# A change to a kernel

A Trainium2 kernel in raw Bass. Each change is traced through the code before it is run; then its result is given, and at the end why.

## The inputs

The reference program's inputs, by name, type and shape:

~~~text
x: float32 [8, 128, 128]
cond_8: float32 [8, 8]
L0_cond_W_base: float32 [128, 128]
L0_cond_b_base: float32 [128]
L0_cond_As: float32 [8, 16, 128]
L0_cond_Bs: float32 [8, 128, 16]
L0_ffn_router_w: float32 [8, 128]
L0_ffn_w1: float32 [8, 512, 128]
L0_ffn_b1: float32 [8, 512]
L0_ffn_w2: float32 [8, 128, 512]
L0_ffn_b2: float32 [8, 128]
L1_cond_W_up: float32 [8, 256, 128]
L1_cond_b_up: float32 [8, 256]
L1_cond_W_gate: float32 [8, 256, 128]
L1_cond_b_gate: float32 [8, 256]
L1_cond_W_down: float32 [8, 128, 256]
L1_cond_b_down: float32 [8, 128]
L1_ffn_Wg: float32 [128, 8]
L1_ffn_W1: float32 [8, 128, 512]
L1_ffn_b1: float32 [8, 512]
L1_ffn_W2: float32 [8, 512, 128]
L1_ffn_b2: float32 [8, 128]
~~~

## The kernel

This version passes the check below. Parts that the changes do not touch are left out, as marked.

~~~python
from contextlib import ExitStack
import numpy as np
import concourse.bass as bass
from concourse import mybir
P = 128
T, C = 1024, 128
NC = T // P
E = 8
R = 16
F = 512
NF = F // P
FW = F + NF
H = 256
K = 2
LORA_SCALE = 32.0 / R
RING = 4
WB_RING = 4
NB = K * T // P
NPAIR = NB + E - 1
CAP = 256
NH = CAP // P
ROW = C + E
SPARSE = 7
SPREADS = 4
PLANES = 5
DENSE = E - SPARSE
NJ = P // E
DIGITS = [2.0 ** -(5 + 4 * s) for s in range(6)]
STEPS = len(DIGITS)
NEG = -3.0e38
F32 = mybir.dt.float32
BF16 = mybir.dt.bfloat16
I32 = mybir.dt.int32
I16 = mybir.dt.int16
U32 = mybir.dt.uint32
# ... lines 36 to 42 stand in the diff
    _AT[_name] = (_n, _n + _w)
    _n += _w
CONSTS = _n
BO, RT, CR, WB, LA, BB = 0, P, P + E, P + 2 * E, 2 * P + 2 * E, 3 * P + 2 * E
FIRST = BB + 1
B2R, C2R, CNR = 0, E * C, 2 * E * C
ROWS = CNR + NC * E
WU, WG, WD, BU, BG, BD = 0, H, 2 * H, 3 * H, 3 * H + 2, 3 * H + 4
CW = 3 * H + 5
def constants():
    t = np.zeros((P, CONSTS), np.float32)
    p = np.arange(P)
# ... lines 55 to 61 stand in the diff
    put("pcol", NC * p[:, None] + T * np.arange(K)[None, :])
    held = np.arange(NC * E) % E
    _n = NC * E
    a, b = _AT["lt"]
    t[:_n, a:b] = held[:, None] < held[None, :]
    a, b = _AT["le"]
    t[:_n, a:b] = held[:, None] <= np.arange(E)[None, :]
    put("slotj", P * np.arange(NPAIR)[None, :] + p[:, None])
    k, c = np.meshgrid(np.arange(K), np.arange(NC), indexing="ij")
    put("dval", c.reshape(1, -1))
    put("cval", np.arange(NC)[None, :])
    put("prow", NC * p[:, None])
    put("same", p[:, None] // NJ == p[None, :] // NJ)
    put("coarse", (p[:, None] % NJ + 1 + NJ * np.arange(2)[None, :]) * DIGITS[0])
    put("steps", (p[:, None] % NJ + 1) * np.array(DIGITS)[None, :])
    put("below", DIGITS[-1] / 2 - (p[:, None] % NJ + 1) * np.array(DIGITS)[None, :])
    return t
def adaln_moe(nc, xT, x, first, second, rows, w1, w2, cond_w, gate_w, v1, c1, v2, consts, out):
    with ExitStack() as ctx:
        def sb(name, shape, dt=F32):
            return ctx.enter_context(nc.sbuf_tensor(name, shape, dt))
        def sem(name):
            return ctx.enter_context(nc.semaphore(name))
        rows0 = nc.dram_tensor("rows0", (T, C), F32).ap()
        rows1 = nc.dram_tensor("rows1", (T, ROW), F32).ap()
        picked = nc.dram_tensor("picked", (K * T, C), F32).ap()
        plane = [nc.dram_tensor(f"plane{e}", (T, C), F32).ap() for e in range(PLANES)]
        bank = [ctx.enter_context(nc.psum_tensor(f"bank{i}", [P, 512], F32)) for i in range(8)]
        xT_sb = sb("xT_sb", [P, T])
# ... lines 91 to 95 left out
        wb_sb = first_sb[:, WB:WB + C]
        a_sb = first_sb[:, LA:LA + C]
        bb_sb = first_sb[:, BB:BB + 1]
        b_sb = sb("b_sb", [P, C])
        w1_sb = sb("w1_sb", [P, E * FW])
        w2_sb = sb("w2_sb", [P, E * NF * C])
        b2_sb = sb("b2_sb", [P, E * C])
        cw_sb = sb("cw_sb", [P, NC, CW])
        gw_sb = sb("gw_sb", [P, P])
        v1_sb = sb("v1_sb", [P, E, F])
        c1_sb = sb("c1_sb", [P, E * NF])
        v2_sb = sb("v2_sb", [P, E, NF, C])
        c2b_sb = sb("c2b_sb", [P, E, C])
        cst = sb("cst", [P, CONSTS])
        crow_sb = sb("crow_sb", [1, NC * E])
        crow = crow_sb[:].rearrange("p (b e) -> p b e", e=E)
# ... lines 112 to 117 stand in the diff
        held = sb("held", [P, 1], BF16)
        ones = sb("ones", [P, P], BF16)
        same = sb("same", [P, P], BF16)
        cr2 = sb("cr2", [P, NC])
        m1s = sb("m1s", [P, NC, E])
        gmat = sb("gmat", [P, 2, NC, E])
        bsc = sb("bsc", [P, T])
        w_eff = sb("w_eff", [P, T])
        c_tok = sb("c_tok", [P, NC, C])
        lg = sb("lg", [P, NC, E])
        lg2 = sb("lg2", [P, NC, E])
        eq = sb("eq", [P, NC, E])
        top = sb("top", [P, K, NC])
        mr = sb("mr", [P, NC])
        sel = sb("sel", [P, K, NC, E])
# ... lines 133 to 137 left out
        pairc = sb("pairc", [P, NPAIR, E])
        pairx = sb("pairx", [P, NPAIR])
        pairs_ = sb("pairs_", [P, NPAIR])
        paire = sb("paire", [P, NPAIR])
        pairm = sb("pairm", [P, NPAIR])
        exi = sb("exi", [1, NPAIR], I32)
        psel = sb("psel", [P, K, NC, E])
        posk = sb("posk", [P, K * NC], I16)
        blk = sb("blk", [P, K * NC], I16)
        loc = sb("loc", [P, K * NC], I16)
        slot1h = sb("slot1h", [P, P, K * NC], BF16)
        blk1h = sb("blk1h", [P, K * NC, NB], BF16)
        blkv = sb("blkv", [P, K * NC, 2, NB], BF16)
        sidx = sb("sidx", [P, NB], I32)
        gidx = sb("gidx", [P, NB], I32)
# ... lines 153 to 157 left out
        wt = sb("wt", [P, K, NC])
# ... lines 159 to 161 left out
        w1_now = sb("w1_now", [P, WB_RING, FW])
        hT = sb("hT", [P, 2, F])
        y0 = sb("y0", [P, 3 * NC, C])
        yt = sb("yt", [P, 2, C])
        got = sb("got", [P, K, NC, C])
        xa = bsc[:].rearrange("p (c d) -> p c d", c=NC)
        cols0 = w2_sb[:, 3 * T:4 * T].bitcast(BF16).rearrange("p (s i) -> p s i", i=K * NC)
        cols1 = xT_sb[:].bitcast(BF16).rearrange("p (s i) -> p s i", i=K * NC)
        pick0 = [got[:, k] for k in range(K)]
# ... lines 171 to 173 left out
        iota_t = y0[:, NC:NC + NC // 2].rearrange("p c d -> p (c d)").bitcast(I16)
        spread_lo = y0[:, 2 * NC:3 * NC].rearrange("p c d -> p (c d)").bitcast(BF16)
        spread_hi = hT[:].rearrange("p r f -> p (r f)").bitcast(BF16)
# ... lines 177 to 180 left out
        part = [(w1_sb, w2_sb)[e // 4][:, T * (e % 4):T * (e % 4) + T] for e in range(PLANES)]
        x1 = c_tok
# ... lines 183 to 211 left out
        posi = sb("posi", [P, NC * E], I16)
        half = sb("half", [P, NC * E], I16)
        loc1 = sb("loc1", [P, E, NC], I16)
        one1 = slot1h[:].rearrange("p s i -> p (s i)").rearrange("p (r s c) -> p r s c", r=2, c=NC)
        hlf1h = sb("hlf1h", [P, NC * E, NH], BF16)
        hlfv = sb("hlfv", [P, NC, E, 2, NH], BF16)
        idx1 = sb("idx1", [P, E * NH], I32)
        xg = sb("xg", [P, E * NH, ROW])
        xsT = xg[:].rearrange("p i r -> p (i r)")[:, 0:NB * P]
        xgT = sb("xgT", [P, 2, CAP])
        h1T = sb("h1T", [P, 2, NF, CAP])
        gb = sb("gb", [P, 2, NH, C])
        Y1_RING = NC // NH
        y1 = x_sb[:].rearrange("p (r h) c -> p r h c", h=NH)
        in_first, in_xT, in_const, in_second, in_w1, in_w2, in_x, in_cw = (sem(n) for n in (
            "in_first", "in_xT", "in_const", "in_second", "in_w1", "in_w2", "in_x", "in_cw"))
        in_gw, in_v, in_crow, in_b2, in_c2b = sem("in_gw"), sem("in_v"), sem("in_crow"), sem("in_b2"), sem("in_c2b")
# ... lines 229 to 234 stand in the diff
        bsc_ready, w_summed, w_eff_ready, cols_ready = (sem(n) for n in (
            "bsc_ready", "w_summed", "w_eff_ready", "cols_ready"))
        pick0_ready = [sem("pick0_ready_0"), sem("pick0_ready_1")]
        hlf1h_ready, hlfv_ready = sem("hlf1h_ready"), [sem("hlfv_ready_0"), sem("hlfv_ready_1")]
        blk1h_ready, blkv_ready = sem("blk1h_ready"), [sem("blkv_ready_0"), sem("blkv_ready_1")]
        projected, c_tok_ready, rows0_written = sem("projected"), sem("c_tok_ready"), sem("rows0_written")
        mask_ready, prefix, onehots, slots = (sem(n) for n in ("mask_ready", "prefix", "onehots", "slots"))
        idx_ready, exi_ready, shift_ready, exp_ready = (sem(n) for n in (
            "idx_ready", "exi_ready", "shift_ready", "exp_ready"))
# ... lines 244 to 249 stand in the diff
        PIECES = [(0, 1), (1, 2), (2, 4), (4, NC)]
        got_in = [sem(f"got_in_{h}") for h in range(len(PIECES))]
        x1_ready, x1_turned, x1T_ready, upgate, silu_ready, hid_ready, down, dT_ready = (sem(n) for n in (
            "x1_ready", "x1_turned", "x1T_ready", "upgate", "silu_ready", "hid_ready", "down", "dT_ready"))
        d_turned, row_ready, logits1, tanh_ready, scT_ready, s_turned, sc_ready, rows1_written = (sem(n) for n in (
            "d_turned", "row_ready", "logits1", "tanh_ready", "scT_ready", "s_turned", "sc_ready", "rows1_written"))
        enough_ready, counted, tau_ready, tau_spread, gteq_ready, prefix1, onehot1, slots1, idx1_ready = (sem(n) for n in (
            "enough_ready", "counted", "tau_ready", "tau_spread", "gteq_ready", "prefix1", "onehot1", "slots1", "idx1_ready"))
        first_tau, rest_ready, below_ready, signs_counted = (sem(n) for n in (
            "first_tau", "rest_ready", "below_ready", "signs_counted"))
        gathered1 = [sem(f"gathered1_{e}") for e in range(E)]
        added = [sem(f"added_{e}") for e in range(E)]
        xg_turned, xgT_ready, h1_ready, h1T_ready, gb_ready, y1_kept, y1_sent = (sem(n) for n in (
            "xg_turned", "xgT_ready", "h1_ready", "h1T_ready", "gb_ready", "y1_kept", "y1_sent"))
        first_third, first_left, second_third, last_third = (sem(n) for n in (
            "first_third", "first_left", "second_third", "last_third"))
        zero_ready, zeroed, out_ready, out_done = sem("zero_ready"), sem("zeroed"), sem("out_ready"), sem("out_done")
        part_in = [sem(f"part_in_{e}") for e in range(PLANES)]
        rest_in = [sem(f"rest_in_{e}") for e in range(PLANES)]
        yd_kept = sem("yd_kept")
        iota_ready, spread_ready, summed = sem("iota_ready"), sem("spread_ready"), sem("summed")
        W1_EARLY, W2_EARLY = 5, 4
        GATHERS_AHEAD = SPARSE
        SCATTERS = NH * SPARSE - SPREADS
        SUM_BANKS = (5, 3)
        FIRST_OTHERS = [(0, 1), (1, SPARSE)]
        OUT_PIECES = [(0, 4), (4, 6), (6, NC)]
        CHUNKS = T // CAP
        HEAD = DENSE * CHUNKS
        UNITS = HEAD + SPARSE
        unit = [(True, SPARSE + d // CHUNKS, d % CHUNKS) for d in range(HEAD)] + [(False, e, 0) for e in range(SPARSE)]
        UP_BANKS = (2, 4, 5, 3)
        SCORE_BANKS = (0, 7)
# ... lines 283 to 288 stand in the diff
            return picked.rearrange("(k p c) d -> k p c d", k=K, c=NC)[k, :, c0:c1_]
        def plane_of(e, g):
            return plane[e].rearrange("(p c) d -> p (c d)", p=P)[:, 512 * g:512 * g + 512]
        block = ctx.enter_context(nc.Block())
        @block.sync
        def _(sp):
            def load(dst, src, s):
                sp.dma_start(dst, src).then_inc(s, 16)
            load(first_sb[:], first, in_first)
            load(xT_sb[:], xT, in_xT)
            load(cst[:], consts, in_const)
            load(b_sb[:], second, in_second)
            W1H, W2H = W1_EARLY * FW, W2_EARLY * NF * C
            load(w1_sb[:, 0:W1H], w1[:, 0:W1H], in_w1)
            load(w2_sb[:, 0:W2H], w2[:, 0:W2H], in_w2)
            load(b2_sb[:], rows[:, B2R:B2R + E * C].to_broadcast([P, E * C]), in_b2)
            for g, (c0, c1_) in enumerate(TOK_PIECES[:-1]):
                sp.wait_ge(c_tok_ready, g + 1)
                load(rows0_of(c0, c1_), c_tok[:, c0:c1_], rows0_written)
# ... lines 308 to 310 left out
            load(w1_sb[:, W1H:], w1[:, W1H:], in_w1_late)
# ... lines 312 to 316 left out
            for e in range(E):
# ... lines 318 to 320 left out
                load(v1_sb[:, e], v1[:, e * F:(e + 1) * F], in_v)
                load(v2_sb[:, e].rearrange("p f c -> p (f c)"), v2[:, e * NF * C:(e + 1) * NF * C], in_v)
            load(x_sb[:], x.rearrange("(c p) d -> p c d", p=P), in_x)
            load(c2b_sb[:].rearrange("p e c -> p (e c)"), rows[:, C2R:C2R + E * C].to_broadcast([P, E * C]), in_c2b)
            sp.wait_ge(scattered, NB * 16)
            for h, (c0, c1_) in enumerate(PIECES):
                load(got[:, 0, c0:c1_], picked_of(0, c0, c1_), got_in[h])
            sp.wait_ge(x1_ready, NC)
            sp.wait_ge(zero_ready, 1)
            for e in range(PLANES):
                load(plane[e].rearrange("(p r) d -> p (r d)", p=P), zero, zeroed)
            sp.wait_ge(row_ready, NC)
            sp.wait_ge(sc_ready, 2)
            load(rows1.rearrange("(p c) d -> p c d", p=P), row[:], rows1_written)
            for e in range(PLANES):
                sp.wait_ge(added[e], 16 * min(NH, SCATTERS - NH * e))
                for g in range(2):
                    load(part[e][:, 512 * g:512 * g + 512], plane_of(e, g), part_in[e] if g == 0 else rest_in[e])
            for g, (c0, c1_) in enumerate(OUT_PIECES):
                if g != 1:
                    sp.wait_ge(out_ready, g + 1)
                    load(out.rearrange("(c p) d -> p c d", p=P)[:, c0:c1_], x1[:, c0:c1_], out_done)
# ... lines 343 to 348 stand in the diff
            def rows_at(idx, i):
                return bass.IndirectOffsetOnAxis(ap=idx[:, i:i + 1].bitcast(U32), axis=0)
            def gather(b):
                if b >= RING:
                    pool.wait_ge(x_turned, b - RING + 1)
                pool.indirect_dma_start(out=xs[:, b % RING], out_offset=None, in_=rows0,
                                        in_offset=rows_at(gidx, b)).then_inc(gathered[b % RING], 16)
            def scatter(b):
                pool.wait_ge(y_kept, min(b + E, NPAIR))
                pool.indirect_dma_start(out=picked, out_offset=rows_at(sidx, b), in_=y0[:, b],
                                        in_offset=None).then_inc(scattered, 16)
            for b in range(1, NB):
                gather(b)
            pool.wait_ge(sidx_ready, 1)
            for b in range(NB):
# ... lines 364 to 366 left out
            pool.iota(iota_t, [[1, NC], [NC, P]], base=0, channel_multiplier=0,
                      allow_small_or_imprecise_dtypes=True).then_inc(iota_ready, 1)
# ... lines 369 to 379 left out
                                            in_offset=None).then_inc(added[e], 16)
            pool.wait_ge(hlf1h_ready, 1)
            for e0, e1 in FIRST_OTHERS:
                pool.tensor_tensor(hlfv[:, :, e0:e1, 1], hlf1h[:].rearrange("p (c e) h -> p c e h", e=E)[:, :, e0:e1],
                                   const("cval").unsqueeze(2).unsqueeze(3).to_broadcast([P, NC, e1 - e0, NH]),
                                   ALU.mult).then_inc(hlfv_ready[1], 1)
            pool.wait_ge(rows1_written, 16)
            for e in range(GATHERS_AHEAD):
                gather1(e)
            pool.wait_ge(zeroed, 16 * PLANES)
            for e in range(PLANES):
                add(e)
                if e + GATHERS_AHEAD < SPARSE:
# ... lines 393 to 399 stand in the diff
            pe.wait_ge(consts_ready, 1)
# ... lines 401 to 421 stand in the diff
            def project(g):
# ... lines 423 to 429 stand in the diff
                pe.matmul(out_ap[:, 0:NC * width], tri[:], m[:, 0:NC * width], start=True, stop=False)
                for d in range(1, NC):
                    pe.matmul(out_ap[:, d * width:NC * width], ones[:], m[:, 0:(NC - d) * width],
# ... lines 433 to 438 stand in the diff
            running_counts(bank[7][:, 0:NC * E], m0, E, last=False)
            pe.wait_ge(held_ready, 1)
# ... lines 441 to 449 stand in the diff
                pe.wait_ge(onehots, i // NC + 1)
                mm = pe.matmul(bank[1][:, 0:2 * NB], slot1h[:, :, i], blkv[:, i].rearrange("p v b -> p (v b)"),
# ... lines 452 to 458 stand in the diff
                        mm = pe.matmul(bank[4][:, 0:P], c_tok[:, c], pick0[k][:, c],
# ... lines 460 to 466 stand in the diff
                    pe.wait_ge(xsT_ready, b - 1)
                pe.transpose(bank[b % 2][:, 0:P], xs[:, b % RING], ident).then_inc(x_turned, 1)
# ... lines 469 to 484 stand in the diff
                mm.then_inc(h_ready, 1)
            def down0(j):
                e = expert[j]
                pe.wait_ge(hT_ready, j + 1)
                if j >= 2:
                    pe.wait_ge(yt_ready, j - 1)
                for f in range(NF):
                    mm = pe.matmul(bank[6 + j % 2][:, 0:C], hT[:, j % 2, P * f:P * f + P],
# ... lines 493 to 502 stand in the diff
                    if j < NPAIR:
                        load_expert(j)
                if j == 2:
                    pe.wait_ge(in_w2, 16)
                if j == 2 + W2_EARLY:
                    pe.wait_ge(in_w2_late, 16)
                if 0 <= j - 2 < NPAIR:
                    down0(j - 2)
            keep_warm(bank[0], 26)
            pe.wait_ge(in_cw, 16 * NC)
            def turn_x1(b):
                pe.wait_ge(x1_ready, b + 1)
                if b >= 1:
                    pe.wait_ge(x1T_ready, b)
                pe.transpose(bank[0][:, 0:P], x1[:, b], ident).then_inc(x1_turned, 1)
            def up_gate(b):
# ... lines 519 to 521 left out
                for m in range(4):
                    mm = pe.matmul(bank[2 + b % 2][:, P * m:P * m + P], cw_sb[:, b, P * m:P * m + P], x1T[:, b % 2],
                                   start=True, stop=True)
                mm.then_inc(upgate, 1)
            def down1(b):
# ... lines 527 to 529 left out
                for h in range(2):
                    mm = pe.matmul(bank[4 + b % 2][:, 0:P], cw_sb[:, b, WD + P * h:WD + P * h + P],
                                   hid[:, b % 2, h], start=(h == 0), stop=(h == 1))
                mm.then_inc(down, 1)
            def turn_d(b):
# ... lines 535 to 541 left out
                pe.transpose(bank[6][:, 0:P], dT[:, P * b:P * b + P], ident).then_inc(d_turned, 1)
            def up1(n, h, parts=(0, 1)):
# ... lines 544 to 550 left out
                for f in parts:
                    fc = 2 * h + f
                    mm = pe.matmul(bank[UP_BANKS[u % 4]][:, CAP * f:CAP * f + CAP], v1_sb[:, e, P * fc:P * fc + P],
                                   rows_in, start=True, stop=True)
                    if f == 1:
                        mm.then_inc(h1_ready, 1)
            pe.wait_ge(in_gw, 32)
            pe.wait_ge(in_v, 16 * 2 * E)
            for b in range(NC + 3):
                if b < NC:
                    turn_x1(b)
                if b == 0:
                    keep_warm(bank[7], 3)
# ... lines 564 to 571 left out
            def turn_scores(g):
                for c in range(4 * g, 4 * g + 4):
                    pe.wait_ge(scT_ready, c + 1)
                    mm = pe.transpose(bank[SCORE_BANKS[g]][:, P * (c % 4):P * (c % 4) + P], scT[:, P * c:P * c + P], ident)
                mm.then_inc(s_turned, 1)
            def count_experts(s):
                pe.wait_ge(enough_ready, s + 1)
                if s == 0:
                    for i in range(2):
                        mm = pe.matmul(bank[1][:, 0:1], same[:], coarse_enough[:, i:i + 1], start=(i == 0), stop=(i == 1))
                else:
                    mm = pe.matmul(bank[1][:, 0:1], same[:], enough[:], start=True, stop=True)
                mm.then_inc(counted, 1)
            def spread_tau():
                pe.wait_ge(tau_ready, 1)
                pe.transpose(bank[0][:, 0:P], tau[:].to_broadcast([P, P]), ident).then_inc(tau_spread, 1)
            def count_ahead():
# ... lines 589 to 591 left out
                for d in range(NC):
                    pe.matmul(at_out, ones[:], gteq[:, 0, d * E:(d + 1) * E].unsqueeze(1).to_broadcast([P, NC, E]),
# ... lines 594 to 596 left out
                pe.matmul(at_out, tri[:], gteq[:, 1], start=False, stop=True).then_inc(prefix1, 1)
            def find_slots(e):
# ... lines 599 to 604 left out
                for c in range(NC):
                    mm = pe.matmul(bank[1][:, 0:2 * NH], one1[:, e % 2, :, c],
                                   hlfv[:, c, e].rearrange("p v h -> p (v h)"), start=(c == 0), stop=(c == NC - 1))
                mm.then_inc(slots1, 1)
            def turn_xg(e):
# ... lines 610 to 612 left out
                for h in range(NH):
                    mm = pe.transpose(bank[0][:, P * h:P * h + P], xg[:, e * NH + h, 0:C], ident)
                mm.then_inc(xg_turned, 1)
            def down_e(n, h):
# ... lines 617 to 630 left out
                for f in range(NF):
                    mm = pe.matmul(bank[y_bank(n, h)][:, C * h:C * h + C], h1T[:, n % 2, f, P * h:P * h + P],
                                   v2_sb[:, e, f], start=(f == 0), stop=(f == NF - 1))
                mm.then_inc(y1_sent, 1)
            def down_both(n):
# ... lines 636 to 641 left out
                for g in range(2):
                    if g == 1:
                        pe.wait_ge(h1T_ready, 4 * n + 4)
                    for h in range(NH):
                        if g == 0 and NH * (n - HEAD) + h >= 3:
                            pe.wait_ge(y1_kept, NH * (n - HEAD) + h - 2)
                        for f in (2 * g, 2 * g + 1):
                            mm = pe.matmul(bank[y_bank(n, h)][:, C * h:C * h + C], h1T[:, n % 2, f, P * h:P * h + P],
                                           v2_sb[:, e, f], start=(f == 0), stop=(f == NF - 1))
                        if g == 1:
                            mm.then_inc(y1_sent, 1)
            def spread_out():
                for n in range(SPREADS):
                    pe.wait_ge(spread_ready, n + 1)
                    pe.wait_ge(last_third, n + 1)
                    for c in range(NC):
                        for k in range(3):
                            mm = pe.matmul(bank[SUM_BANKS[c // 4]][:, P * (c % 4):P * (c % 4) + P],
# ... lines 660 to 662 left out
                        if n == SPREADS - 1 and c % 4 == 3:
                            mm.then_inc(summed, 1)
# ... lines 665 to 710 left out
                    turn_xg(2)
                if n == UNITS - 1:
                    up1(n, 1)
                down_both(n - 1)
                if n < UNITS - 1:
                    up1(n, 1)
            for h in range(NH):
                down_e(UNITS - 1, h)
            spread_out()
        @block.scalar
        def _(act):
            act.dma_start(crow_sb[:], rows[:, CNR:CNR + NC * E]).then_inc(in_crow, 16)
            act.wait_ge(in_second, 16)
# ... lines 724 to 750 stand in the diff
            act.activation(scrap[:], bb_sb, ACT.Silu)
            act.activation(cols1, const("iota").unsqueeze(2).to_broadcast([P, P, K * NC]), ACT.Copy).then_inc(cols_ready, 1)
# ... lines 753 to 772 stand in the diff
            def take_x1(b):
                act.wait_ge(x1_turned, b + 1)
                if b >= 2:
                    act.wait_ge(upgate, b - 1)
                act.activation(x1T[:, b % 2], bank[0][:, 0:P], ACT.Copy).then_inc(x1T_ready, 1)
            def silu(b):
                act.wait_ge(upgate, b + 1)
                if b >= 2:
                    act.wait_ge(hid_ready, b - 1)
                for h in range(2):
                    ins = act.activation(su[:, b % 2, h], bank[2 + b % 2][:, P * h:P * h + P], ACT.Silu,
                                         bias=cw_sb[:, b, BU + h:BU + h + 1])
                ins.then_inc(silu_ready, 1)
            def take_d(b):
                act.wait_ge(down, b + 1)
                act.activation(dT[:, P * b:P * b + P], bank[4 + b % 2][:, 0:P], ACT.Identity,
                               bias=cw_sb[:, b, BD:BD + 1]).then_inc(dT_ready, 1)
            def take_row(b):
                act.wait_ge(d_turned, b + 1)
                act.activation(row[:, b, 0:C], bank[6][:, 0:P], ACT.Copy).then_inc(row_ready, 1)
# ... lines 793 to 807 left out
            def take_scores(g):
                act.wait_ge(s_turned, g + 1)
                first_of_each = bank[SCORE_BANKS[g]][:].rearrange("p (c e j) -> p c e j", c=4, j=NJ)[:, :, :, 0]
                act.activation(sc[:, 4 * g:4 * g + 4], first_of_each, ACT.Copy)
                act.activation(row[:, 4 * g:4 * g + 4, C:ROW], first_of_each, ACT.Copy).then_inc(sc_ready, 1)
            def take_xg(e):
# ... lines 814 to 816 left out
                act.activation(xgT[:, e % 2], bank[0][:, 0:CAP], ACT.Copy).then_inc(xgT_ready, 1)
            def gelu(n, h):
# ... lines 819 to 822 left out
                for f in range(2):
                    fc = 2 * h + f
                    act.activation(h1T[:, n % 2, fc], bank[UP_BANKS[(2 * n + h) % 4]][:, CAP * f:CAP * f + CAP],
                                   ACT.Gelu, bias=c1_sb[:, e * NF + fc:e * NF + fc + 1]).then_inc(h1T_ready, 1)
            def take_yd(n):
                _, e, q = unit[n]
                act.wait_ge(y1_sent, NH * n + NH)
                act.activation(yd[:, e - SPARSE, NH * q:NH * q + NH], bank[6 + n % 2][:, 0:NH * C], ACT.Copy).then_inc(yd_kept, 1)
            def count_signs(s):
                act.wait_ge(below_ready, s - 1)
                act.activation(reached[:, 0:SHARE], rest[:, 0:SHARE], ACT.Sign, bias=below[:], scale=-1.0,
# ... lines 834 to 837 left out
            act.activation(rest, scT, ACT.Identity, bias=tau[:], scale=-1.0).then_inc(rest_ready, 1)
# ... lines 839 to 851 left out
            for e0, e1 in FIRST_OTHERS:
                act.activation(hlfv[:, :, e0:e1, 0], hlf1h[:].rearrange("p (c e) h -> p c e h", e=E)[:, :, e0:e1], ACT.Identity,
                               scale=const("prow")).then_inc(hlfv_ready[0], 1)
# ... lines 855 to 872 left out
            def store(g):
                c0, c1_ = OUT_PIECES[g]
                act.wait_ge(out_ready, g + 1)
                act.dma_start(out.rearrange("(c p) d -> p c d", p=P)[:, c0:c1_], x1[:, c0:c1_]).then_inc(out_done, 16)
            for n in range(0, SPREADS, NH):
                for m in range(n, n + NH):
                    act.wait_ge(y1_kept, SCATTERS + m + 1)
                    act.activation(thirds[:, m, 0], y1_of(m), ACT.Copy).then_inc(first_third, 1)
                for m in range(n, n + NH):
                    act.wait_ge(first_left, m + 1)
                    act.activation(thirds[:, m, 1], left[:, m], ACT.Copy).then_inc(second_third, 1)
            store(1)
        @block.vector
        def _(v):
            done = [0]
            def link(ins):
                done[0] = done[0] + 1
                ins.then_inc(dve, 1)
                v.wait_ge(dve, done[0])
            def bc(ap, dim, n):
                return ap.unsqueeze(dim).to_broadcast([*ap.shape[:dim], n, *ap.shape[dim:]])
            def int_sum(out_ap, in_ap):
# ... lines 895 to 900 stand in the diff
            v.wait_ge(m1_ready, 1)
            v.tensor_tensor(m1s[:], bc(bank[0][:, 0:E], 1, NC), bc(cr2[:], 2, E), ALU.mult).then_inc(m1s_ready, 1)
            v.wait_ge(in_crow, 16)
            link(v.tensor_reduce(cmax[:], crow, AX.X, ALU.max))
            link(v.tensor_tensor(carg[:], crow, bc(cmax[:], 2, E), ALU.is_equal))
            v.wait_ge(g_ready, 1)
            v.tensor_copy(gmat[:].rearrange("p v b e -> p (v b e)"), bank[1][:, 0:2 * NC * E]).then_inc(gmat_ready, 1)
            v.wait_ge(in_const, 16)
            v.tensor_copy(tri[:], const("tri"))
            v.tensor_copy(same[:], const("same"))
            v.tensor_copy(iota[:], const("iota"))
            v.tensor_copy(ltle[:], cst[:, _AT["lt"][0]:_AT["le"][1]])
            link(v.tensor_tensor(carg[:], carg[:], bc(const("rev")[0:1], 1, NC), ALU.mult))
# ... lines 914 to 919 left out
            for k in range(K):
                src = (lg, lg2)[k]
                link(v.tensor_reduce(top[:, k], src[:], AX.X, ALU.max))
                link(v.tensor_tensor(eq[:], src[:], bc(top[:, k], 2, E), ALU.is_equal))
                link(v.tensor_tensor(eq[:], eq[:], bc(const("rev"), 1, NC), ALU.mult))
                link(v.tensor_reduce(mr[:], eq[:], AX.X, ALU.max))
                link(v.tensor_tensor(sel[:, k], eq[:], bc(mr[:], 2, E), ALU.is_equal))
# ... lines 927 to 935 left out
            link(v.tensor_tensor(psel[:], sel[:], bc(pos, 1, K), ALU.mult))
# ... lines 937 to 939 left out
            v.tensor_tensor(blk1h[:], bc(iota[:, 0:NB], 1, K * NC), bc(blk[:], 2, NB), ALU.is_equal).then_inc(blk1h_ready, 1)
            v.wait_ge(blk1h_ready, 1)
            v.tensor_tensor(blkv[:, :, 1], blk1h[:], bc(const("dval"), 2, NB), ALU.mult).then_inc(blkv_ready[1], 1)
            v.wait_ge(cols_ready, 1)
            for k in range(K):
                v.tensor_tensor(slot1h[:, :, NC * k:NC * k + NC], cols0[:, :, NC * k:NC * k + NC],
                                bc(loc[:, NC * k:NC * k + NC], 1, P), ALU.is_equal).then_inc(onehots, 1)
            def pick_block(k):
                v.tensor_tensor(pick0[k], bc(const("iota"), 1, NC), bc(posk[:, NC * k:NC * k + NC], 2, P),
                                ALU.is_equal).then_inc(pick0_ready[k], 1)
            pick_block(1)
            v.wait_ge(slots, 1)
            int_sum(sidx[:], bank[1][:, 0:2 * NB].rearrange("p (v b) -> p b v", v=2)).then_inc(sidx_ready, 1)
# ... lines 953 to 956 left out
            link(v.tensor_scalar(cl[:], cinc[:], float(K * T - 1), None, ALU.min))
            link(v.tensor_scalar(cb[:], cl[:], 7, None, ALU.logical_shift_right))
            link(v.tensor_tensor(passed[:], cb[:], const("iota")[:, 0:E], ALU.add))
            link(v.tensor_tensor(pairc[:], bc(passed[:], 1, NPAIR), bc(const("iota")[:, 0:NPAIR], 2, E), ALU.is_lt))
# ... lines 961 to 963 left out
            def load_expert(j):
                expert[j] = v.value_load(exi[0:1, j:j + 1], min_val=max(0, j - NB + 1), max_val=min(j, E - 1))
            def take_w1(j):
# ... lines 967 to 969 left out
                if j >= WB_RING:
                    v.wait_ge(hT_ready, j - WB_RING + 1)
                v.tensor_copy(w1_now[:, j % WB_RING], w1_sb[:, bass.ds(e * FW, FW)]).then_inc(w1_now_ready, 1)
            v.wait_ge(exi_ready, 1)
            v.wait_ge(in_w1, 16)
            for j in range(1, WB_RING - 1):
                load_expert(j)
                take_w1(j)
            load_expert(WB_RING - 1)
            link(v.scalar_tensor_tensor(pairs_[:], pairx[:], float(-P), const("slotj"), ALU.mult, ALU.add))
            link(v.tensor_tensor(pairc[:], bc(cinc[:], 1, NPAIR), bc(pairs_[:], 2, E), ALU.is_le))
            link(v.tensor_reduce(paire[:], pairc[:], AX.X, ALU.add))
            v.tensor_tensor(pairm[:], paire[:], pairx[:], ALU.is_equal).then_inc(pairm_ready, 1)
# ... lines 983 to 995 left out
            for j in range(NPAIR):
                n = j + WB_RING - 1
                if n < NPAIR:
                    take_w1(n)
                if n + 1 < NPAIR:
# ... lines 1001 to 1009 left out
            def add_first(c):
                for h, (c0, c1_) in enumerate(PIECES):
                    if c == c0:
# ... lines 1013 to 1017 left out
            def gate_up(b):
# ... lines 1019 to 1021 left out
                for h in range(2):
                    ins = v.scalar_tensor_tensor(hid[:, b % 2, h], bank[2 + b % 2][:, P * (2 + h):P * (3 + h)],
                                                 cw_sb[:, b, BG + h:BG + h + 1], su[:, b % 2, h], ALU.add, ALU.mult)
                ins.then_inc(hid_ready, 1)
            def score_batch(b):
# ... lines 1027 to 1030 left out
                for i in range(2):
                    v.tensor_scalar(reached[:, P * i:P * i + P], now, const("coarse")[:, i:i + 1], None, ALU.is_ge, ALU.add,
# ... lines 1033 to 1050 left out
            steps = const("steps")
            link(v.tensor_reduce(coarse_sum[:], coarse_n[:], AX.X, ALU.add))
            v.tensor_scalar(coarse_enough[:], coarse_sum[:], float(CAP), None, ALU.is_ge).then_inc(enough_ready, 1)
            v.wait_ge(cols_ready, 2)
# ... lines 1055 to 1059 left out
            for s in range(2, STEPS):
                v.wait_ge(counted, s)
                from_here = const("below")[:, 2:3] if s == 2 else ahead[:]
# ... lines 1063 to 1075 left out
                if s + 1 < STEPS:
                    link(v.tensor_tensor(ahead[:], found[:], const("below")[:, s + 1:s + 2], ALU.add))
# ... lines 1078 to 1087 left out
            ins = v.tensor_tensor(at, sc[:], bc(tau_all, 1, NC), ALU.is_equal)
            ins.then_inc(gteq_ready, 1)
# ... lines 1090 to 1100 left out
            v.tensor_tensor(hlf1h[:], bc(iota[:, 0:NH], 1, NC * E), bc(half[:], 2, NH), ALU.is_equal).then_inc(hlf1h_ready, 1)
            def place(e):
                if e >= 2:
                    v.wait_ge(slots1, e - 1)
                v.tensor_tensor(one1[:, e % 2], cols1[:, :, 0:NC], bc(loc1[:, e], 1, P),
                                ALU.is_equal).then_inc(onehot1, 1)
# ... lines 1107 to 1110 left out
            def spread_rows():
# ... lines 1112 to 1114 left out
                for n in range(SPREADS):
                    v.tensor_scalar(spread1h[n], iota_t, idx1f[:, n:n + 1], None, ALU.is_equal).then_inc(spread_ready, 1)
# ... lines 1117 to 1148 left out
            def take_dense(d, chunks):
                c0, c1_ = NH * chunks[0], NH * chunks[-1] + NH
                v.wait_ge(yd_kept, CHUNKS * d + chunks[-1] + 1)
                now = yd[:, d, c0:c1_]
                link(v.tensor_tensor(now, now, bc(c2b_sb[:, SPARSE + d], 1, c1_ - c0), ALU.add))
                for c in range(c0, c1_):
                    ins = add_dense(d, c, yd[:, d, c])
                link(ins)
# ... lines 1157 to 1179 left out
            for g, (c0, c1_) in enumerate(OUT_PIECES):
                v.wait_ge(summed, c0 // 4 + 1)
                o = C * (c0 % 4)
                v.tensor_tensor(acc[:, C * c0:C * c1_], acc[:, C * c0:C * c1_],
                                bank[SUM_BANKS[c0 // 4]][:, o:o + C * (c1_ - c0)], ALU.add).then_inc(out_ready, 1)
def kernel(x, cond_8, L0_cond_W_base, L0_cond_b_base, L0_cond_As, L0_cond_Bs, L0_ffn_router_w, L0_ffn_w1,
# ... lines 1186 to 1189 left out
    a = np.asarray
    table = constants()
    xf = a(x).reshape(T, C)
    parts = (P, E, F // P, C)
    cond_w = np.concatenate([
# ... lines 1195 to 1197 left out
        a(L1_cond_b_down).reshape(E, P, 1)], axis=2)
    laid_out = {
        "xT": xf.T,
        "x": xf,
        "first": np.concatenate([
            a(L0_cond_Bs).transpose(1, 0, 2).reshape(C, E * R), a(L0_ffn_router_w).T,
            np.repeat(a(cond_8).T, R, axis=0), a(L0_cond_W_base), a(L0_cond_As).reshape(E * R, C),
            a(L0_cond_b_base).reshape(C, 1)], axis=1),
        "second": a(L0_cond_Bs).transpose(0, 2, 1).reshape(E * R, C),
        "w1": np.concatenate([a(L0_ffn_w1).transpose(2, 0, 1), a(L0_ffn_b1).reshape(E, NF, P).transpose(2, 0, 1)],
                             axis=2).reshape(P, E * FW),
        "rows": np.concatenate([a(L0_ffn_b2).reshape(1, E * C), a(L1_ffn_b2).reshape(1, E * C),
                                a(cond_8).reshape(1, NC * E)], axis=1),
        "w2": a(L0_ffn_w2).transpose(2, 0, 1).reshape(NF, P, E, C).transpose(1, 2, 0, 3).reshape(P, E * NF * C),
        "cond_w": cond_w,
        "gate_w": np.repeat(a(L1_ffn_Wg), NJ, axis=1),
        "v1": a(L1_ffn_W1).transpose(1, 0, 2).reshape(C, E * F),
        "c1": a(L1_ffn_b1).reshape(E, NF, P).transpose(2, 0, 1).reshape(P, E * NF),
        "v2": a(L1_ffn_W2).reshape(E, NF, P, C).transpose(2, 0, 1, 3).reshape(P, E * NF * C),
# ... lines 1217 to 1220 left out
    for name in ("xT", "x", "first", "second", "rows", "w1", "w2", "cond_w", "gate_w", "v1", "c1", "v2", "consts"):
        v = laid_out[name]
        v = np.ascontiguousarray(v)
# ... lines 1224 to 1229 left out
~~~

## The check

Each version is built for the chip and then run in the instruction-level simulator with its race detector on. The run must end, and the outputs must be finite and agree with the reference within bounds. A version can fail by a data race, a semaphore race, a deadlock, NaN or inf, wrong values, a read of memory that it has not written, or a refusal by the build. The simulator fills memory that was never written with NaN and refuses most reads of bytes that still belong to an earlier tile. The race detector takes semaphore waits and drains, with what follows from them, as order. Queue order serves between TensorE's matmuls and transposes, except in the row-tile case below; on another engine it does not order a compute instruction's write after an earlier compute instruction's read, whatever the distance. It also counts as data races, when nothing orders them, two engines on one PSUM bank and 32-partition quadrant, reads included; two matmuls from different row tiles of one tiling mode into one bank and quadrant; and two Pool instructions in which different Q7 cores both read or both write the same 16 partitions, the cores being counted from each operand's start partition. A wait on an engine's compute instruction covers its earlier compute instructions. Most reads of SBUF or PSUM bytes last written under another tensor's name are refused, padding included.

## Change 1, to the kernel above

~~~diff
--- before.py
+++ after.py
@@ -36,7 +36,7 @@
 ALU = mybir.AluOpType
 ACT = mybir.ActivationFunctionType
 AX = mybir.AxisListType
-_WIDTHS = [("ident", P), ("tri", P), ("iota", P), ("rev", E), ("pcol", K), ("lt", NC * E), ("le", E),
+_WIDTHS = [("tri", P), ("iota", P), ("rev", E), ("pcol", K), ("lt", NC * E), ("le", E),
            ("slotj", NPAIR), ("dval", K * NC), ("cval", NC), ("prow", 1), ("same", P), ("coarse", 2), ("steps", STEPS), ("below", STEPS)]
 _AT, _n = {}, 0
 for _name, _w in _WIDTHS:
@@ -55,7 +55,6 @@
     def put(name, v):
         a, b = _AT[name]
         t[:, a:b] = v
-    put("ident", np.eye(P))
     put("tri", p[:, None] < p[None, :])
     put("iota", p[None, :])
     put("rev", E - np.arange(E)[None, :])
@@ -112,6 +111,8 @@
         def const(name):
             a, b = _AT[name]
             return cst[:, a:b]
+        diag = sb("diag", [P, P], I16)
+        ident_sb = sb("ident_sb", [P, P])
         tri = sb("tri", [P, P], BF16)
         iota = sb("iota", [P, P], BF16)
         ltle = sb("ltle", [P, NC * E + E], BF16)
@@ -229,6 +230,7 @@
         in_w1_late, in_w2_late = sem("in_w1_late"), sem("in_w2_late")
         dve = sem("dve_steps")
         consts_ready = sem("consts_ready")
+        diag_ready, ident_ready = sem("diag_ready"), sem("ident_ready")
         cexp_ready = sem("cexp_ready")
         cr2_ready, m1_ready, m1s_ready, g_ready, gmat_ready, logits = (sem(n) for n in (
             "cr2_ready", "m1_ready", "m1s_ready", "g_ready", "gmat_ready", "logits"))
@@ -244,6 +246,7 @@
         held_in, held_ready, sidx_ready, pairm_ready, y0_cleared, yt_ready = (sem(n) for n in (
             "held_in", "held_ready", "sidx_ready", "pairm_ready", "y0_cleared", "yt_ready"))
         gathered = [sem(f"gathered_{q}") for q in range(RING)]
+        h0_ready = sem("h0_ready")
         x_turned, xsT_ready, w1_now_ready, h_ready, hT_ready, y_ready, y_kept, scattered, xa_ready = (
             sem(n) for n in ("x_turned", "xsT_ready", "w1_now_ready", "h_ready", "hT_ready",
                              "y_ready", "y_kept", "scattered", "xa_ready"))
@@ -283,6 +286,7 @@
         def y_bank(n, h):
             return 6 + n % 2 if n < HEAD else (6, 7, 1)[(NH * (n - HEAD) + h) % 3]
         TOK_PIECES = [(0, 4), (4, 6), (6, NC)]
+        TOK_BANKS = (5, 6, 1)
         def rows0_of(c0, c1_):
             return rows0.rearrange("(p c) d -> p c d", p=P)[:, c0:c1_]
         def picked_of(k, c0, c1_):
@@ -343,6 +347,8 @@
             sp.wait_ge(out_done, 16 * len(OUT_PIECES))
         @block.gpsimd
         def _(pool):
+            pool.iota(diag[:], [[1, P]], base=0, channel_multiplier=-1,
+                      allow_small_or_imprecise_dtypes=True).then_inc(diag_ready, 1)
             pool.memset(y0[:, 0:NB], 0.0).then_inc(y0_cleared, 1)
             pool.wait_ge(idx_ready, 1)
             pool.wait_ge(rows0_written, 16 * len(TOK_PIECES))
@@ -393,7 +399,7 @@
                     gather1(e + GATHERS_AHEAD)
         @block.tensor
         def _(pe):
-            ident = const("ident")
+            ident = ident_sb[:]
             def keep_warm(out_bank, n):
                 for _ in range(n):
                     pe.matmul(out_bank[:], ones[:], ones[:].unsqueeze(1).to_broadcast([P, 4, P]), start=True, stop=True)
@@ -401,21 +407,21 @@
             keep_warm(bank[7], 6)
             pe.wait_ge(in_first, 16)
             pe.matmul(bank[0][:, 0:E], bT_sb, rt_sb, start=True, stop=True).then_inc(m1_ready, 1)
-            keep_warm(bank[7], 1)
+            def base_weights(g):
+                pe.matmul(bank[2 + g][:], wb_sb, ident.unsqueeze(1).to_broadcast([P, 4, P]), start=True, stop=False)
+            pe.wait_ge(ident_ready, 1)
+            base_weights(0)
             rt_all = rt_sb.unsqueeze(1).to_broadcast([P, NC, E])
             pe.matmul(bank[1][:, 0:NC * E], wb_sb, rt_all, start=True, stop=False)
             pe.wait_ge(m1s_ready, 1)
             pe.matmul(bank[1][:, 0:NC * E], a_sb, m1s[:].rearrange("p b e -> p (b e)"), start=False, stop=True)
             pe.matmul(bank[1][:, NC * E:2 * NC * E], bb_sb.to_broadcast([P, P]), rt_all, start=True, stop=True).then_inc(g_ready, 1)
-            keep_warm(bank[7], 3)
+            base_weights(1)
             pe.wait_ge(in_xT, 16)
             pe.wait_ge(gmat_ready, 1)
             for c in range(NC):
                 mm = pe.matmul(bank[4][:, E * c:E * c + E], xT_sb[:, P * c:P * c + P], gmat[:, 0, c], start=True, stop=True)
             mm.then_inc(logits, 1)
-            pe.wait_ge(in_const, 16)
-            for g in range(2):
-                pe.matmul(bank[2 + g][:], wb_sb, ident.unsqueeze(1).to_broadcast([P, 4, P]), start=True, stop=False)
             def sum_weights(g):
                 pe.wait_ge(bsc_ready, 4 * g + 4)
                 pe.matmul(bank[2 + g][:], a_sb, bsc[:, 512 * g:512 * g + 512], start=False, stop=True).then_inc(w_summed, 1)
@@ -423,7 +429,7 @@
                 c0, c1_ = TOK_PIECES[g]
                 pe.wait_ge(w_eff_ready, c0 // 4 + 1)
                 for c in range(c0, c1_):
-                    mm = pe.matmul(bank[(5, 6, 4)[g]][:, P * (c - c0):P * (c - c0) + P], xT_sb[:, P * c:P * c + P],
+                    mm = pe.matmul(bank[TOK_BANKS[g]][:, P * (c - c0):P * (c - c0) + P], xT_sb[:, P * c:P * c + P],
                                    w_eff[:, P * c:P * c + P], start=True, stop=True)
                 mm.then_inc(projected, 1)
             def running_counts(out_ap, m, width, last=True):
@@ -433,6 +439,8 @@
                               start=False, stop=last and d == NC - 1)
             sum_weights(0)
             sum_weights(1)
+            for g in range(len(TOK_PIECES)):
+                project(g)
             pe.wait_ge(mask_ready, 1)
             m0 = mask[:].rearrange("p c e -> p (c e)")
             pe.matmul(bank[0][0:NC * E, 0:1], m0, ones[:, 0:1], start=True, stop=True).then_inc(held_in, 1)
@@ -441,9 +449,8 @@
             held_all = held[0:NC * E].to_broadcast([NC * E, P])
             pe.matmul(bank[7][:, 0:NC * E], held_all, ltle[0:NC * E, 0:NC * E], start=False, stop=True)
             pe.matmul(bank[0][:, 0:E], held_all, ltle[0:NC * E, NC * E:NC * E + E], start=True, stop=True).then_inc(prefix, 1)
-            for g in range(len(TOK_PIECES)):
-                project(g)
-            keep_warm(bank[3], 3)
+            keep_warm(bank[3], 5)
+            pe.wait_ge(c_tok_ready, len(TOK_PIECES))
             for blkv_part in blkv_ready:
                 pe.wait_ge(blkv_part, 1)
             for i in range(K * NC):
@@ -452,7 +459,6 @@
                                start=(i == 0), stop=(i == K * NC - 1))
             mm.then_inc(slots, 1)
             def pick_first():
-                pe.wait_ge(c_tok_ready, len(TOK_PIECES))
                 for n, k in enumerate((1, 0)):
                     pe.wait_ge(pick0_ready[k], 1)
                     for c in range(NC):
@@ -460,7 +466,6 @@
                                        start=(n == 0 and c == 0), stop=(n == K - 1 and c == NC - 1))
                 mm.then_inc(x_turned, 1)
             pick_first()
-            keep_warm(bank[3], 2)
             def turn_x(b):
                 pe.wait_ge(gathered[b % RING], 16 * ((b - 1) // RING) + 16)
                 if b >= 2:
@@ -469,16 +474,21 @@
             expert = {0: 0}
             def load_expert(j):
                 expert[j] = pe.value_load(exi[0:1, j:j + 1], min_val=max(0, j - NB + 1), max_val=min(j, E - 1))
+            def up0():
+                pe.wait_ge(in_w1, 16)
+                pe.wait_ge(xsT_ready, 1)
+                for f in range(NF):
+                    mm = pe.matmul(bank[(2, 5)[f // 2]][:, P * (f % 2):P * (f % 2) + P], w1_sb[:, P * f:P * f + P],
+                                   xsT[:, 0:P], start=True, stop=True)
+                    if f % 2:
+                        mm.then_inc(h0_ready, 1)
             def up(j):
-                if j:
-                    pe.wait_ge(w1_now_ready, j)
-                else:
-                    pe.wait_ge(in_w1, 16)
+                pe.wait_ge(w1_now_ready, j)
                 pe.wait_ge(xsT_ready, min(j, NB - 1) + 1)
                 if j >= 2:
                     pe.wait_ge(hT_ready, j - 1)
                 e = expert[j]
-                w1_of = w1_now[:, j % WB_RING] if j else w1_sb[:, 0:FW]
+                w1_of = w1_now[:, j % WB_RING]
                 for f in range(NF):
                     mm = pe.matmul(bank[2 + j % 2][:, P * f:P * f + P], w1_of[:, P * f:P * f + P],
                                    xsT[:, bass.ds((j - e) * P, P)], start=True, stop=True)
@@ -493,10 +503,15 @@
                                    w2_sb[:, bass.ds(e * (NF * C) + f * C, C)], start=(f == 0), stop=(f == NF - 1))
                 mm.then_inc(y_ready, 1)
             for j in range(1, NPAIR + 2):
-                if 1 < j < NB:
+                if 2 < j < NB:
                     turn_x(j)
                 if 0 <= j - 1 < NPAIR:
-                    up(j - 1)
+                    if j == 1:
+                        up0()
+                    else:
+                        up(j - 1)
+                    if j == 2:
+                        turn_x(2)
                     if j == 1:
                         turn_x(1)
                         pe.wait_ge(exi_ready, 1)
@@ -724,27 +739,26 @@
             act.wait_ge(cr2_ready, 1)
             for c in range(NC):
                 act.activation(bsc[:, C * c:C * c + C], b_sb[:], ACT.Identity, scale=cr2[:, c:c + 1]).then_inc(bsc_ready, 1)
-            act.wait_ge(in_const, 16)
-            act.activation(cols0, const("iota").unsqueeze(2).to_broadcast([P, P, K * NC]), ACT.Copy).then_inc(cols_ready, 1)
             for g in range(2):
                 act.wait_ge(w_summed, g + 1)
                 act.activation(w_eff[:, 512 * g:512 * g + 512], bank[2 + g][:], ACT.Copy).then_inc(w_eff_ready, 1)
             def take_c(g):
                 c0, c1_ = TOK_PIECES[g]
                 act.wait_ge(projected, g + 1)
-                act.activation(c_tok[:, c0:c1_].rearrange("p c d -> p (c d)"), bank[(5, 6, 4)[g]][:, 0:C * (c1_ - c0)],
+                act.activation(c_tok[:, c0:c1_].rearrange("p c d -> p (c d)"), bank[TOK_BANKS[g]][:, 0:C * (c1_ - c0)],
                                ACT.Copy).then_inc(c_tok_ready, 1)
-            take_c(0)
+            for g in range(len(TOK_PIECES)):
+                take_c(g)
+            act.wait_ge(c_tok_ready, len(TOK_PIECES))
+            c0, c1_ = TOK_PIECES[-1]
+            act.dma_start(rows0_of(c0, c1_), c_tok[:, c0:c1_]).then_inc(rows0_written, 16)
+            act.wait_ge(in_const, 16)
+            act.activation(cols0, const("iota").unsqueeze(2).to_broadcast([P, P, K * NC]), ACT.Copy).then_inc(cols_ready, 1)
             act.wait_ge(blk1h_ready, 1)
             for k in range(K):
                 ins = act.activation(blkv[:, NC * k:NC * k + NC, 0], blk1h[:, NC * k:NC * k + NC], ACT.Identity,
                                      scale=const("pcol")[:, k:k + 1])
             ins.then_inc(blkv_ready[0], 1)
-            take_c(1)
-            take_c(2)
-            act.wait_ge(c_tok_ready, len(TOK_PIECES))
-            c0, c1_ = TOK_PIECES[-1]
-            act.dma_start(rows0_of(c0, c1_), c_tok[:, c0:c1_]).then_inc(rows0_written, 16)
             act.wait_ge(shift_ready, 1)
             act.activation(expd[:], shifted[:], ACT.Exp).then_inc(exp_ready, 1)
             act.activation(den[:], dif2[:], ACT.Exp).then_inc(exp_ready, 1)
@@ -753,20 +767,30 @@
             def take_x(b):
                 act.wait_ge(x_turned, b + 1)
                 act.activation(xsT[:, P * b:P * b + P], bank[b % 2 if b else 4][:, 0:P], ACT.Identity, bias=bb_sb).then_inc(xsT_ready, 1)
+            def take_h0(parts):
+                for f in parts:
+                    act.wait_ge(h0_ready, f // 2 + 1)
+                    ins = act.activation(hT[:, 0, P * f:P * f + P], bank[(2, 5)[f // 2]][:, P * (f % 2):P * (f % 2) + P], ACT.Relu,
+                                         bias=w1_sb[:, F + f:F + f + 1])
+                if parts[-1] == NF - 1:
+                    ins.then_inc(hT_ready, 1)
             def take_h(j):
-                act.wait_ge(h_ready, j + 1)
+                act.wait_ge(h_ready, j)
                 if j >= 2:
                     act.wait_ge(y_ready, j - 1)
-                w1_of = w1_now[:, j % WB_RING] if j else w1_sb[:, 0:FW]
+                w1_of = w1_now[:, j % WB_RING]
                 for f in range(NF):
                     ins = act.activation(hT[:, j % 2, P * f:P * f + P], bank[2 + j % 2][:, P * f:P * f + P], ACT.Relu,
                                          bias=w1_of[:, F + f:F + f + 1])
                 ins.then_inc(hT_ready, 1)
-            for j in range(NPAIR + 1):
+            take_x(0)
+            take_h0((0, 1))
+            take_x(1)
+            take_h0((2, 3))
+            for j in range(2, NPAIR + 1):
                 if j < NB:
                     take_x(j)
-                if 0 <= j - 1 < NPAIR:
-                    take_h(j - 1)
+                take_h(j - 1)
             act.wait_ge(scattered, NB * 16)
             for h, (c0, c1_) in enumerate(PIECES):
                 act.dma_start(got[:, 1, c0:c1_], picked_of(1, c0, c1_)).then_inc(got_in[h], 16)
@@ -895,6 +919,8 @@
                 with nc.allow_low_precision(reason="integers, exact in float32"):
                     return v.tensor_reduce(out_ap, in_ap, AX.X, ALU.add)
             v.memset(ones[:], 1.0).then_inc(consts_ready, 1)
+            v.wait_ge(diag_ready, 1)
+            v.tensor_scalar(ident_sb[:], diag[:], 0.0, None, ALU.is_equal).then_inc(ident_ready, 1)
             v.wait_ge(in_first, 16)
             v.tensor_scalar(cr2[:], cr_sb, LORA_SCALE, None, ALU.mult).then_inc(cr2_ready, 1)
             v.wait_ge(cr2_ready, 1)
~~~

### Trace

**Step 1, the hunks in order.**
- `_WIDTHS` and `constants()`: column group "ident" (128 fp32) leaves `cst`.
- New SBUF tensors: `diag` [128,128] I16 and `ident_sb` [128,128] fp32.
- New semaphores: `diag_ready`, `ident_ready`, `h0_ready`. New tuple: `TOK_BANKS = (5, 6, 1)`.
- Pool: an `iota` into `diag` goes before the `y0` memset.
- PE start: `ident` is `ident_sb`. `base_weights(0/1)` (banks 2, 3) moves up, replacing some `keep_warm(bank[7])`, and the `in_const` wait goes.
- PE: `project` uses banks 5, 6, 1 and moves before `mask_ready`. The `c_tok_ready` wait moves ahead of the slot matmuls.
- PE: `up0` uses banks 2 and 5. `turn_x(2)` now follows `up(1)`.
- ACT: all `take_c` calls and the `rows0` DMA come before `cols0` and `blkv`. `take_h0` is split in two, and `take_h` waits `h_ready >= j`.
- DVE: `ident_sb` is built from `diag`.

**Step 2, the identity.** Pool writes `j - p`, from -127 to 127, which fits I16. DVE waits `diag_ready >= 1`, then `tensor_scalar(..., 0.0, None, ALU.is_equal)` gives 1.0 where j = p and 0.0 elsewhere. The Trainium skill says VectorE computes in fp32 and converts integers exactly below 2^24, so the result is exact. Output is fp32, the same dtype as the old table, so matmuls and transposes keep their operand types. PE waits `ident_ready` before `base_weights(0)`, and all later PE uses follow it.

**Step 3, what went with PE's `in_const` wait?** PE also reads `tri`, `ltle` and `same`, which are DVE copies. DVE waits `in_const` before those copies, and `mask_ready` comes later in DVE order; a wait on it covers the earlier copies. PE's running counts still wait `mask_ready`. On ACT, `cols0` and `scale=const("pcol")` both sit behind the moved `act.wait_ge(in_const, 16)`. The earlier ACT work reads `b_sb`, `cr2` and PSUM only.

**Step 4, banks 2 and 3 opened early.** Group 0 opens in bank 2 with `start=True, stop=False`. The matmuls between go to banks 1, 3 and 4. No other `start` touches bank 2 or 3 before `sum_weights` adds with `start=False`, so the written bits survive. `wb_sb` arrives under `in_first`, which is waited before. Before reuse of bank 3 by `keep_warm(bank[3], 5)`, PE waited `w_eff_ready`: for piece (4, 6), 4//4+1 = 2, so both ACT reads are finished.

**Step 5, bank 1 for the third token piece.** Does `project(2)` overwrite `g` while DVE reads it? PE waited `gmat_ready` before the logits, which is DVE's copy of bank 1. The piece has two chunks, columns 0:256. ACT reads them in `take_c(2)`, raising `c_tok_ready` to 3. The slot matmuls then write bank 1 columns 0:2*NB (NB = 16, so 32 columns), and PE has just waited `c_tok_ready >= 3`. That moved wait is the closing line.

**Step 6, bank 4.** It now holds the logits until `pick_first`. DVE reads them to form `lg`, well before `pick_block(1)` increments `pick0_ready[1]`. PE waits that semaphore before its first matmul there, and the logits read precedes it in DVE order. `c_tok` as an operand is covered by the wait in step 5, which is earlier on the same PE queue.

**Step 7, can the new order deadlock?** PE: sum_weights, project 0..2, mask, prefix, `c_tok_ready`, `blkv`. ACT: bsc, w_eff twice, take_c 0..2, DMA, `cols0`, `blk1h_ready`. Project needs only `w_eff_ready`; take_c needs only `projected`. DVE reaches `blk1h` after `prefix`, which no longer stands behind any projection wait. DVE then waits `cols_ready`, signalled before ACT waits `blk1h_ready`. No cycle appears. `rows0_written` still totals 48: two SP loads and one ACT DMA, the last after ACT waits its own `c_tok_ready`.

**Step 8, `cols0` written later.** Its bytes are `w2_sb[:, 3072:4096]`; the early w2 load covers 0:2048, so it is disjoint. The wait before the late w2 load is left out; DVE's `onehots` still follow `cols_ready`.

**Step 9, `up0` and `take_h0`.** f = 0, 1 go to bank 2 columns 0:128 and 128:256, then `h0_ready = 1`; f = 2, 3 go to the same columns of bank 5, then 2. ACT waits 1 for f = 0, 1, and 2 for f = 2, 3. Could ACT read bank 2 while PE writes it? PE is in bank 5, then bank 1 (`turn_x(1)`), then bank 3 (`up(1)`), then bank 0 (`turn_x(2)`). Bank 2 returns in `up(2)` behind `hT_ready >= 1`, raised by the f = 3 activation after all four reads. Bank 5's former content was read before `c_tok_ready` 3. The bias read `w1_sb[:, F + f]` follows `h0_ready`, whose PE producer waited `in_w1`.

**Step 10, pipeline counts.** `up(1)` makes `h_ready` 1 and `take_h(1)` waits 1; `up(7)` makes 7 and `take_h(7)` waits 7; NPAIR = 23, so `up(22)` makes 22 and `take_h(22)` waits 22. `hT_ready` is j+1 as before, so `down0(j)` matches. `take_h(2)` overwrites `hT[:, 0]` behind `y_ready >= 1`. `w1_now` slot 1 is refilled at j = 5 behind `hT_ready >= 2`, after `take_h(1)`.

**Step 11, the swapped turns.** `up(1)` needs `xsT_ready` 2. ACT reaches `take_x(1)` after `take_h0((0, 1))`, which needs only `h0_ready` 1. ACT's `take_x(2)` precedes `take_h(1)`, but PE issues `turn_x(2)` without waiting for `take_h(1)`. `down0(0)` comes after it and needs `hT_ready` 1, already independent. `turn_x(3)` reuses bank 1 behind `xsT_ready >= 2`. `x_turned` keeps its order 1, 2, 3, so the gather ring is unchanged.

**Step 12, space.** `cst` loses 512 bytes per partition; `diag` adds 256 and `ident_sb` 512: net growth 256 bytes. The whole total cannot be formed here. Three semaphores are added to a list that looks short of the 256 on the core, of which some are reserved.

**Step 13, weighing.** No fault is found on the printed lines. The riskiest new access is bank 1 holding token piece 2 just before the slot matmuls; it is closed by `pe.wait_ge(c_tok_ready, len(TOK_PIECES))`. The split `up0` banks come next, closed by `hT_ready`. Residual doubt lies in left-out lines that might use `h_ready` or bank 5. The forecast is a pass.

Verdict before the run: it passes the check (chance of passing: 90 in 100).

### Result

The version passed the check. It also gave the right result on a Trainium2 chip.

## Why change 1 passed

A near version failed with a data race:

~~~text
PsumBankConflict: PSUM bank conflict (core 0): Activation READ(bank2) and the earlier PE WRITE(bank2) both use PSUM bank 2, partitions 0-31, and nothing orders them: the earlier instruction is PE instruction #82 and engine Activation is only synchronized with PE instructions through #79.
Prior Instruction I-594 :  PE Matmult out=[dt.float32@bank2_set+384:[[512, 128], [1, 128]]] in=[dt.float32@xg_set:[[2176, 128], [1, 128]], dt.float32@w1_sb_set+384:[[4128, 128], [1, 128]]] start_tensor_calc=True stop_tensor_calc=True tile_size=(128, 128) tile_position=(0, 0)  update:S[h0_ready]++1
[cut]
~~~

From that version to this one (the hunks that bear on the fault; one other is left out):

~~~diff
--- before.py
+++ after.py
@@ -475,21 +475,23 @@
             def load_expert(j):
                 expert[j] = pe.value_load(exi[0:1, j:j + 1], min_val=max(0, j - NB + 1), max_val=min(j, E - 1))
+            def up0():
+                pe.wait_ge(in_w1, 16)
+                pe.wait_ge(xsT_ready, 1)
+                for f in range(NF):
+                    mm = pe.matmul(bank[(2, 5)[f // 2]][:, P * (f % 2):P * (f % 2) + P], w1_sb[:, P * f:P * f + P],
+                                   xsT[:, 0:P], start=True, stop=True)
+                    if f % 2:
+                        mm.then_inc(h0_ready, 1)
             def up(j):
-                if j:
-                    pe.wait_ge(w1_now_ready, j)
-                else:
-                    pe.wait_ge(in_w1, 16)
+                pe.wait_ge(w1_now_ready, j)
                 pe.wait_ge(xsT_ready, min(j, NB - 1) + 1)
                 if j >= 2:
                     pe.wait_ge(hT_ready, j - 1)
                 e = expert[j]
-                w1_of = w1_now[:, j % WB_RING] if j else w1_sb[:, 0:FW]
+                w1_of = w1_now[:, j % WB_RING]
                 for f in range(NF):
                     mm = pe.matmul(bank[2 + j % 2][:, P * f:P * f + P], w1_of[:, P * f:P * f + P],
                                    xsT[:, bass.ds((j - e) * P, P)], start=True, stop=True)
-                    if j == 0:
-                        mm.then_inc(h0_ready, 1)
-                if j:
-                    mm.then_inc(h_ready, 1)
+                mm.then_inc(h_ready, 1)
             def down0(j):
                 e = expert[j]
@@ -765,6 +770,6 @@
             def take_h0(parts):
                 for f in parts:
-                    act.wait_ge(h0_ready, f + 1)
-                    ins = act.activation(hT[:, 0, P * f:P * f + P], bank[2][:, P * f:P * f + P], ACT.Relu,
+                    act.wait_ge(h0_ready, f // 2 + 1)
+                    ins = act.activation(hT[:, 0, P * f:P * f + P], bank[(2, 5)[f // 2]][:, P * (f % 2):P * (f % 2) + P], ACT.Relu,
                                          bias=w1_sb[:, F + f:F + f + 1])
                 if parts[-1] == NF - 1:
~~~

The easiest place to break was pair 0, where ACT starts reading the hidden products before PE has finished writing them. The near version put all four products in bank 2 and raised `h0_ready` after each. `act.wait_ge(h0_ready, f + 1)` let ACT begin at count 1. The message matches: the write is at `bank2_set+384`, the f = 3 product, PE #82, while ACT is synchronized only through #79. That is likely f = 0, and the reader is likely the first `take_h0` activation; its name is cut. The columns differ, but the bank and the quadrant are the same.

This version writes `bank[(2, 5)[f // 2]]` and increments only `if f % 2`. Count 1 therefore means that both bank 2 products are complete, and PE is then writing bank 5. `act.wait_ge(h0_ready, f // 2 + 1)` demands count 2 before bank 5 is read. Bank 2 returns only in `up(2)`, behind `pe.wait_ge(hT_ready, j - 1)`, and `hT_ready` rises after the last `take_h0` read.

The deciding rule is the Trainium skill's PSUM page: guard PSUM by bank and quadrant, not by address. The message applies the same rule.

The trace in hindsight. The forecast was right. Step 9 decided it: it asks "Could ACT read bank 2 while PE writes it?" and answers with bank 5.

Step 7 is false in "no longer stands behind any projection wait". `project(g)` now precedes the running counts on PE, so `prefix` newly stands behind `w_eff_ready`. No cycle follows, since ACT raises that count before it waits on `blk1h_ready`.

Step 3 is false in "reads `b_sb`, `cr2` and PSUM only". The `rows0` DMA, issued by ACT ahead of the `in_const` wait, reads `c_tok`.

Steps 3, 6 and 8 leaned on left-out lines: the `mask_ready` increment, the logits read and the wait before the late w2 load. The pass settles, for the simulator, step 13's doubt about unseen uses of `h_ready` or bank 5.

To carry over. When a change lets ScalarE start reading a group of matmul outputs before the group is finished, list the bank of every matmul still to come at that semaphore count. Each must lie in another bank or quadrant than the read, or wait until the read is done, as `up(2)` does here; disjoint columns of one bank do not help.
